# A change to a kernel

A Trainium2 kernel in raw Bass. Each change is traced through the code before it is run; then its result is given, and at the end why.

## The inputs

From the reference program:

~~~python
kernel_name = 'mk_xattn_seq_d1_seqx_r8_172d52'
_drawn_inputs = setup_inputs
def setup_inputs(seed: int=0):
    np.random.seed(seed)
    _w = jnp.asarray
    def _rec_inputs():
        import jax
        import jax.numpy as jnp
        _rk = jax.random.key(seed)
        x = 7.22e-05 + 1 * jax.random.normal(jax.random.fold_in(_rk, 1), (8, 100, 128), jnp.float32)
        _lenS = 100 - jax.random.randint(jax.random.fold_in(_rk, 7), (8,), 0, max(1, 100 // 4) + 1, jnp.int32)
        _lenS2 = 1444 - jax.random.randint(jax.random.fold_in(_rk, 8), (8,), 0, max(1, 1444 // 4) + 1, jnp.int32)
        _ctx_1024P = jax.random.normal(jax.random.fold_in(_rk, 11), (8, 16, 128), jnp.float32)
        _ctx_1024c = jax.random.dirichlet(jax.random.fold_in(_rk, 511), 0.3 * jnp.ones((16,), jnp.float32), (8, 1444))
        _ctx_1024t = jnp.einsum('bsk,bkd->bsd', _ctx_1024c, _ctx_1024P)
        _ctx_1024t = _ctx_1024t * jax.lax.rsqrt(jnp.mean(jnp.square(_ctx_1024t)) + 1e-12) * 0.953939
        ctx_1024 = 4.13588e-05 + 0.999923 * (_ctx_1024t + 0.3 * jax.random.normal(jax.random.fold_in(_rk, 611), (8, 1444, 128), jnp.float32))
        return (x, ctx_1024)
    x, ctx_1024 = _rec_inputs()
    def _L0_xattn_setup():
        import jax, jax.numpy as jnp
        import numpy as np
        N_HEAD, M_DIM, K_DIM, V_DIM = (16, 128, 64, 64)
        LN_EPS = 1e-05
        key = jax.random.key(seed)
        ks = jax.random.split(key, 10)
        B, L = (4, 256)
        q = jax.random.normal(ks[0], (B, L, M_DIM), dtype=jnp.float32)
        k = jax.random.normal(ks[1], (B, L, M_DIM), dtype=jnp.float32)
        v = jax.random.normal(ks[2], (B, L, M_DIM), dtype=jnp.float32)
        s = 1.0 / np.sqrt(M_DIM)
        W_qs = jax.random.normal(ks[3], (M_DIM, N_HEAD * K_DIM), dtype=jnp.float32) * s
        W_ks = jax.random.normal(ks[4], (M_DIM, N_HEAD * K_DIM), dtype=jnp.float32) * s
        W_vs = jax.random.normal(ks[5], (M_DIM, N_HEAD * V_DIM), dtype=jnp.float32) * s
        fc_w = jax.random.normal(ks[6], (N_HEAD * V_DIM, M_DIM), dtype=jnp.float32) * (1.0 / np.sqrt(N_HEAD * V_DIM))
        fc_b = jnp.zeros((M_DIM,), dtype=jnp.float32)
        ln_g = jnp.ones((M_DIM,), dtype=jnp.float32)
        ln_b = jnp.zeros((M_DIM,), dtype=jnp.float32)
        return {'q': q, 'k': k, 'v': v, 'W_qs': W_qs, 'W_ks': W_ks, 'W_vs': W_vs, 'fc_w': fc_w, 'fc_b': fc_b, 'ln_g': ln_g, 'ln_b': ln_b}
    _L0_xattn_all = _L0_xattn_setup()
    _L0_xattn_in = {k: v for k, v in _L0_xattn_all.items() if k in ('W_qs', 'W_ks', 'W_vs', 'fc_w', 'fc_b', 'ln_g', 'ln_b')}
    del _L0_xattn_all
    return {'x': x, 'ctx_1024': ctx_1024, 'L0_xattn_W_qs': _L0_xattn_in['W_qs'], 'L0_xattn_W_ks': _L0_xattn_in['W_ks'], 'L0_xattn_W_vs': _L0_xattn_in['W_vs'], 'L0_xattn_fc_w': _L0_xattn_in['fc_w'], 'L0_xattn_fc_b': _L0_xattn_in['fc_b'], 'L0_xattn_ln_g': _L0_xattn_in['ln_g'], 'L0_xattn_ln_b': _L0_xattn_in['ln_b']}
def setup_inputs(seed=0):
    import zlib
    import numpy as np
    out = dict(_drawn_inputs(seed))
    spreads = {'L0_xattn_fc_b': (0.0, 0.1), 'L0_xattn_ln_g': (1.0, 0.2), 'L0_xattn_ln_b': (0.0, 0.1)}
    factors = {}
    for name, (base, spread) in spreads.items():
        noise = np.random.default_rng([zlib.crc32(name.encode()), seed]).standard_normal(out[name].shape)
        drawn = base * np.exp(spread * noise) if base else spread * noise
        out[name] = jnp.asarray(drawn.astype(out[name].dtype))
    for name, factor in factors.items():
        out[name] = (out[name] * factor).astype(out[name].dtype)
    return out
~~~

## The kernel

This version passes the check below.

~~~python
from contextlib import ExitStack
import concourse.bass as bass
from concourse import mybir
F32 = mybir.dt.float32
F32R = mybir.dt.float32r
ALU = mybir.AluOpType
ACT = mybir.ActivationFunctionType
AX = mybir.AxisListType
P = 128
HEADS = 16
KD = 64
TEMPERATURE = float(KD) ** 0.5
LN_EPS = 1e-5
SLOTS = 12
CHUNKS = 3
CS = SLOTS // CHUNKS
QG = 4
RING = 5
TBANKS = 2
GROUPS = [range(0, 3), range(3, 6), range(6, 9), range(9, 13)]
NG = len(GROUPS)
SIDE = {1: [("rb_prev", 3)], 4: [("proj", 0), ("rb", 0), ("q", 0)], 5: [("ctxT", 0)], 6: [("ctxT", 1)],
        7: [("rb", 1), ("q", 1)], 8: [("ctxT", 2)], 10: [("rb", 2), ("q", 2)], 12: [("q", 3)]}
NEXT = ("q", "ctxT")
PREV = ("rb_prev", "proj")
def cross_attention(nc, x, ctx, w_q, w_k, w_v, fc_w, fc_b, ln_g, ln_b, out):
    B, Q, D = x.shape
    K = ctx.shape[1]
    V = fc_w.shape[1]
    ROWS = HEADS * Q
    TILES = -(-ROWS // P)
    PAIRS = HEADS * KD // P
    FULL, REST = divmod(K, SLOTS)
    assert D == P and V == P and Q <= P and REST == CS and TILES == GROUPS[-1].stop
    def keys_on(c):
        return FULL + 1 if c == 0 else FULL
    WIDTH = [CS * keys_on(c) for c in range(CHUNKS)]
    START = [sum(WIDTH[:c]) for c in range(CHUNKS)]
    assert sum(WIDTH) == K and max(WIDTH) <= 512
    def rows(t):
        return min(P, ROWS - P * t)
    def group_of(t):
        return next(g for g in range(NG) if t in GROUPS[g])
    def group_rows(g):
        return sum(rows(t) for t in GROUPS[g])
    NC = CHUNKS * TILES
    QBLOCKS = HEADS // QG
    QB = QG * Q
    def q_block_of(t):
        return (P * t + rows(t) - 1) // QB
    def step_entries(t):
        scores = [("s", t + 1, c) for c in range(CHUNKS)]
        side = [(kind, t, n) for kind, n in SIDE.get(t, [])]
        return side + scores if t == TILES - 1 else scores + side
    order = [e for t in range(TILES) for e in step_entries(t)]
    bank_of = {e: n % RING for n, e in enumerate(order)}
    if len(order) % RING == 1:
        bank_of[order[-1]] = 1
    early = ([("xT", n) for n in range(2)] + [("wqT", n) for n in range(2)] + [("wkT", n) for n in range(2)]
             + [("A", n) for n in range(4)] + [("ctxT", c) for c in range(CHUNKS)] + [("q", n) for n in range(4)]
             + [("s", 0, c) for c in range(CHUNKS)] + [("wvT", n) for n in range(2)] + [("M", n) for n in range(4)])
    early_bank = {e: n % RING for n, e in enumerate(early)}
    def copied(e):
        return sum(f[0] not in ("s", "q", "ctxT") for f in early[:early.index(e) + 1])
    with ExitStack() as stack:
        def sb(name, shape, dt=F32):
            return stack.enter_context(nc.sbuf_tensor(name, shape, dt))
        def sem(name):
            return stack.enter_context(nc.semaphore(name))
        ident = sb("ident", [P, P])
        one = sb("one", [P, 1, 1])
        ctx_in = sb("ctx_in", [P, SLOTS, P])
        ctx_hi = sb("ctx_hi", [P, SLOTS, P], F32R)
        ctx_lo = sb("ctx_lo", [P, SLOTS, P], F32R)
        ctxT_hi = sb("ctxT_hi", [P, 2, K], F32R)
        ctxT_lo = sb("ctxT_lo", [P, 2, K], F32R)
        q_hi = sb("q_hi", [P, TILES * P], F32R)
        q_lo = sb("q_lo", [P, TILES * P], F32R)
        weights = sb("weights", [P, 2, K])
        wt_hi = [sb(f"wt_hi{i}", [P, SLOTS, group_rows(2 + i)], F32R) for i in range(2)]
        wt_lo = [sb(f"wt_lo{i}", [P, SLOTS, group_rows(2 + i)], F32R) for i in range(2)]
        mx = sb("mx", [P, TILES, CHUNKS])
        neg_max = sb("neg_max", [P, TILES])
        row_sum = sb("row_sum", [P, TILES, CHUNKS])
        total = sb("total", [P, TILES])
        recip = sb("recip", [P, TILES])
        recip_rows = sb("recip_rows", [P, group_rows(NG - 1)])
        attended = sb("attended", [P, ROWS])
        A = sb("A", [P, HEADS, P])
        M = sb("M", [P, HEADS, P])
        xT = sb("xT", [P, B * Q])
        x_in = sb("x_in", [Q, B, P])
        x_res = sb("x_res", [Q, B, P])
        w_in = sb("w_in", [P, HEADS * KD])
        wk_in = sb("wk_in", [P, HEADS * KD])
        wT = sb("wT", [P, PAIRS, P])
        wkT = sb("wkT", [P, PAIRS, P])
        fc_in = sb("fc_in", [P, PAIRS, P])
        rows_in = sb("rows_in", [Q, 3, P])
        y = sb("y", [Q, P])
        y_sum, y_mean, squares = sb("y_sum", [Q, 1]), sb("y_mean", [Q, 1]), sb("squares", [Q, 1])
        centred = sb("centred", [Q, P])
        z = sb("z", [Q, B, P])
        var = sb("var", [Q, B])
        std = sb("std", [Q, B])
        rstd = sb("rstd", [Q, B])
        ring = [stack.enter_context(nc.psum_tensor(f"ring{i}", [P, 512], F32)) for i in range(RING)]
        tbank = [stack.enter_context(nc.psum_tensor(f"tbank{i}", [P, CS, P], F32)) for i in range(TBANKS)]
        pv = stack.enter_context(nc.psum_tensor("pv", [P, 512], F32))
        ident_zeroed, ident_ready = sem("ident_zeroed"), sem("ident_ready")
        filler_set = sem("filler_set")
        x_loaded, wq_loaded, wk_loaded, wv_loaded = sem("x_loaded"), sem("wq_loaded"), sem("wk_loaded"), sem("wv_loaded")
        fc_loaded, rows_loaded, ctx_loaded = sem("fc_loaded"), sem("rows_loaded"), sem("ctx_loaded")
        early_filled, early_copied = sem("early_filled"), sem("early_copied")
        x_res_ready = sem("x_res_ready")
        scores_ready = sem("scores_ready")
        chunk_max = sem("chunk_max")
        max_ready = sem("max_ready")
        exp_done = sem("exp_done")
        wt_ready = sem("wt_ready")
        wt_hi_done = sem("wt_hi_done")
        wt_lo_done = sem("wt_lo_done")
        pv_done = sem("pv_done")
        total_ready = sem("total_ready")
        recip_ready = sem("recip_ready")
        rb_ready = sem("rb_ready")
        rb_copied = sem("rb_copied")
        attended_done = sem("attended_done")
        q_ready, q_hi_done, q_lo_done = sem("q_ready"), sem("q_hi_done"), sem("q_lo_done")
        ctxT_ready, ctxT_hi_done, ctxT_lo_done = sem("ctxT_ready"), sem("ctxT_hi_done"), sem("ctxT_lo_done")
        ctx_hi_done, ctx_lo_done = sem("ctx_hi_done"), sem("ctx_lo_done")
        proj_ready = sem("proj_ready")
        y_ready, mean_ready, centred_ready = sem("y_ready"), sem("mean_ready"), sem("centred_ready")
        squares_ready, z_ready = sem("squares_ready"), sem("z_ready")
        var_ready, std_ready, rstd_ready, result_ready, stored = sem("var_ready"), sem("std_ready"), sem("rstd_ready"), sem("result_ready"), sem("stored")
        def batches(eng, body):
            body(0, True, False)
            with eng.Fori(1, B - 1) as b:
                body(b, False, False)
            body(B - 1, False, True)
        def in_batch(kind, first, last):
            return not (first and kind in PREV) and not (last and kind in NEXT)
        def side_work(t, first, last):
            return [(kind, n) for kind, n in SIDE.get(t, []) if in_batch(kind, first, last)]
        def there(e, first, last):
            if e[0] == "s":
                return not (last and e[1] == TILES)
            return in_batch(e[0], first, last)
        def read_out(e, b):
            kind, t, n = e
            if kind == "s":
                return exp_done, b * NC + (CHUNKS * t + n + 1)
            if kind == "q":
                return q_lo_done, b * QBLOCKS + (QBLOCKS + n + 1)
            if kind == "ctxT":
                return ctxT_lo_done, b * CHUNKS + (CHUNKS + n + 1)
            if kind == "proj":
                return y_ready, b
            return rb_copied, b * NG + (n + 1 - (NG if kind == "rb_prev" else 0))
        def early_read_out(e):
            if e[0] in ("s", "q", "ctxT"):
                n = e[2] if e[0] == "s" else e[1]
                return {"s": exp_done, "q": q_lo_done, "ctxT": ctxT_lo_done}[e[0]], n + 1
            return early_copied, copied(e)
        def bank_free(e, b, first, last):
            bank = bank_of[e]
            before = [f for f in order[:order.index(e)] if bank_of[f] == bank and there(f, first, last)]
            if before:
                return read_out(before[-1], b)
            if first:
                return early_read_out([f for f in early if early_bank[f] == bank][-1])
            return read_out([f for f in order if bank_of[f] == bank][-1], b - 1)
        block = stack.enter_context(nc.Block())
        def load_ctx(sp, b):
            sp.dma_start(ctx_in[0:FULL, :, :],
                         ctx[b, 0:SLOTS * FULL, :].rearrange("(p s) d -> p s d", s=SLOTS)).then_inc(ctx_loaded, 16)
            sp.dma_start(ctx_in[FULL:FULL + 1, 0:CS, :],
                         ctx[b, SLOTS * FULL:K, :].rearrange("(p s) d -> p s d", s=CS)).then_inc(ctx_loaded, 16)
        @block.sync
        def _(sp):
            sp.dma_start(x_in[:, :, :], x.rearrange("b q d -> q b d")).then_inc(x_loaded, 16)
            sp.dma_start(w_in[:, :], w_q).then_inc(wq_loaded, 16)
            load_ctx(sp, 0)
            sp.dma_start(fc_in[:, :, :], fc_w.rearrange("(n p) d -> p n d", p=P)).then_inc(fc_loaded, 16)
            sp.wait_ge(early_filled, copied(("wqT", 1)))
            sp.dma_start(w_in[:, :], w_v).then_inc(wv_loaded, 16)
            def body(b, first, last):
                if last:
                    return
                sp.wait_ge(ctx_lo_done, b * CHUNKS + CHUNKS)
                sp.wait_ge(ctxT_ready, b * CHUNKS + CHUNKS)
                load_ctx(sp, b + 1)
            batches(sp, body)
            sp.wait_ge(result_ready, B // 2)
            sp.dma_start(out[0:B // 2].rearrange("b q d -> q b d"), z[:, 0:B // 2, :]).then_inc(stored, 16)
            sp.wait_ge(result_ready, B)
            sp.dma_start(out[B // 2:B].rearrange("b q d -> q b d"), z[:, B // 2:B, :]).then_inc(stored, 16)
            sp.wait_ge(stored, 32)
        @block.gpsimd
        def _(pool):
            pool.memset(ident[:, :], 0.0).then_inc(ident_zeroed, 1)
            pool.wait_ge(ident_zeroed, 1)
            pool.affine_select(out=ident[:, :], in_=ident[:, :], compare_op=ALU.not_equal, fill=1.0, base=0,
                               pattern=[[-1, P]], channel_multiplier=1).then_inc(ident_ready, 1)
            pool.memset(one[:, :, :], 1.0).then_inc(filler_set, 1)
            for part in (q_hi, q_lo):
                pool.memset(part[:, ROWS:TILES * P].bitcast(F32), 0.0).then_inc(filler_set, 1)
            def body(b, first, last):
                if first:
                    pool.wait_ge(filler_set, 1)
                pool.wait_ge(ctx_loaded, b * 32 + 32)
                for c in range(CHUNKS):
                    part = (slice(0, keys_on(c)), slice(CS * c, CS * c + CS))
                    if not first:
                        pool.wait_ge(pv_done, b * NG * CHUNKS + (c + 1 - CHUNKS))
                    pool.tensor_tensor(ctx_hi[part], ctx_in[part],
                                       one[0:keys_on(c), :, :].broadcast_to([keys_on(c), CS, P]), ALU.mult).then_inc(ctx_hi_done, 1)
                    pool.wait_ge(ctx_hi_done, b * CHUNKS + c + 1)
                    pool.tensor_tensor(ctx_lo[part], ctx_in[part], ctx_hi[part].bitcast(F32), ALU.subtract)\
                        .then_inc(ctx_lo_done, 1)
                if first:
                    pool.wait_ge(x_loaded, 16)
                    pool.wait_ge(rows_loaded, 48)
                    pool.tensor_tensor(x_res[:, :, :], x_in[:, :, :],
                                       rows_in[:, 0:1, :].broadcast_to([Q, B, P]), ALU.add).then_inc(x_res_ready, 1)
            batches(pool, body)
        @block.tensor
        def _(pe):
            def scores(dst, parity, t, c):
                lhs = slice(P * t, P * t + P)
                keys = slice(START[c], START[c] + WIDTH[c])
                o = dst[:, 0:WIDTH[c]]
                pe.matmul(o, q_hi[:, lhs], ctxT_hi[:, parity, keys], start=True, stop=False)
                pe.matmul(o, q_hi[:, lhs], ctxT_lo[:, parity, keys], start=False, stop=False)
                pe.matmul(o, q_lo[:, lhs], ctxT_hi[:, parity, keys], start=False, stop=True).then_inc(scores_ready, 1)
            def transpose_ctx(dst, c):
                n = keys_on(c)
                for i in range(CS):
                    last = pe.transpose(dst[:, n * i:n * i + n], ctx_in[0:n, CS * c + i, :], ident[0:n, 0:n])
                last.then_inc(ctxT_ready, 1)
            def project_queries(dst, b, n):
                for i in range(QG):
                    last = pe.matmul(dst[:, Q * i:Q * i + Q], A[:, QG * n + i, :], xT[:, bass.ds(b * Q, Q)],
                                     start=True, stop=True)
                last.then_inc(q_ready, 1)
            pe.wait_ge(ident_ready, 1)
            for n, e in enumerate(early):
                dst = ring[early_bank[e]]
                if n >= RING:
                    pe.wait_ge(*early_read_out(early[n - RING]))
                kind = e[0]
                if kind == "xT":
                    pe.wait_ge(x_loaded, 16)
                    for i in range(B // 2):
                        last = pe.transpose(dst[:, Q * i:Q * i + Q], x_in[:, B // 2 * e[1] + i, :], ident[0:Q, 0:Q])
                elif kind in ("wqT", "wkT", "wvT"):
                    source, loaded = {"wqT": (w_in, wq_loaded), "wkT": (wk_in, wk_loaded), "wvT": (w_in, wv_loaded)}[kind]
                    pe.wait_ge(loaded, 16)
                    for i in range(4):
                        pair = 4 * e[1] + i
                        last = pe.transpose(dst[:, P * i:P * i + P], source[:, P * pair:P * pair + P], ident[:, :])
                elif kind in ("A", "M"):
                    pe.wait_ge(early_copied, copied(("wkT", 1) if kind == "A" else ("wvT", 1)))
                    if kind == "M":
                        pe.wait_ge(fc_loaded, 16)
                    right = wkT if kind == "A" else fc_in
                    for i in range(4):
                        h = 8 * (e[1] // 2) + 2 * i + e[1] % 2
                        half = slice(KD * (h % 2), KD * (h % 2) + KD)
                        last = pe.matmul(dst[:, P * i:P * i + P], wT[half, h // 2, :], right[half, h // 2, :],
                                         start=True, stop=True)
                elif kind == "ctxT":
                    pe.wait_ge(ctx_loaded, 32)
                    transpose_ctx(dst, e[1])
                elif kind == "q":
                    pe.wait_ge(early_copied, copied(("A", 2 * (e[1] // 2) + 1)))
                    project_queries(dst, 0, e[1])
                else:
                    pe.wait_ge(ctxT_lo_done, e[2] + 1)
                    pe.wait_ge(q_lo_done, 1)
                    pe.wait_ge(filler_set, 3)
                    scores(dst, 0, 0, e[2])
                if kind not in ("ctxT", "q", "s"):
                    last.then_inc(early_filled, 1)
            def body(b, first, last):
                def next_scores(t, c):
                    e = ("s", t + 1, c)
                    dst = ring[bank_of[e]]
                    pe.wait_ge(*bank_free(e, b, first, last))
                    ahead = t == TILES - 1
                    tile, at = (0, b + 1) if ahead else (t + 1, b)
                    if c == 0:
                        pe.wait_ge(q_lo_done, at * 4 + q_block_of(tile) + 1)
                    if ahead:
                        pe.wait_ge(ctxT_lo_done, at * CHUNKS + c + 1)
                    scores(dst, at % 2, tile, c)
                def transpose_weights(t, c):
                    k = CHUNKS * t + c
                    n = keys_on(c)
                    dst = tbank[k % TBANKS]
                    pe.wait_ge(exp_done, b * NC + k + 1)
                    if k >= TBANKS or not first:
                        pe.wait_ge(wt_lo_done, b * NC + (k - TBANKS + 1 if k >= TBANKS else -((NC - 1 - k) % TBANKS)))
                    for i in range(CS):
                        at = START[c] + n * i
                        done = pe.transpose(dst[0:n, i, :], weights[:, t % 2, at:at + n], ident[:, :])
                    done.then_inc(wt_ready, 1)
                def side(t, kind, n):
                    dst = ring[bank_of[kind, t, n]]
                    pe.wait_ge(*bank_free((kind, t, n), b, first, last))
                    if kind == "q":
                        project_queries(dst, b + 1, n)
                    elif kind == "ctxT":
                        pe.wait_ge(ctx_loaded, b * 32 + 64)
                        transpose_ctx(dst, n)
                    elif kind == "proj":
                        pe.wait_ge(attended_done, b * NG)
                        for h in range(HEADS):
                            done = pe.matmul(dst[0:Q, 0:V], attended[:, Q * h:Q * h + Q], M[:, h, :],
                                             start=(h == 0), stop=(h == HEADS - 1))
                        done.then_inc(proj_ready, 1)
                    else:
                        pe.wait_ge(recip_ready, b * NG + (n + 1 - (NG if kind == "rb_prev" else 0)))
                        spread(dst, n)
                def context_product(t):
                    g = group_of(t)
                    c = t - GROUPS[g].start
                    if c >= CHUNKS or (first and g == 0):
                        return
                    pending = g - 1 if g else NG - 1
                    group_number = b * NG + g - 1
                    ahead = b * NC + CHUNKS * (GROUPS[g].start - 1) + c + 1
                    pe.wait_ge(wt_lo_done, ahead)
                    if g == 1:
                        pe.wait_ge(ctx_lo_done, b * CHUNKS + c + 1)
                    if c == 0 and not (first and g == 1):
                        pe.wait_ge(attended_done, group_number)
                    product_chunk(pending, c)
                for t in range(TILES):
                    ahead = not (last and t == TILES - 1)
                    if t == TILES - 1:
                        for kind, n in side_work(t, first, last):
                            side(t, kind, n)
                    for c in range(CHUNKS):
                        if ahead:
                            next_scores(t, c)
                        transpose_weights(t, c)
                    if t < TILES - 1:
                        for kind, n in side_work(t, first, last):
                            side(t, kind, n)
                    context_product(t)
            def product_chunk(g, c):
                n = keys_on(c)
                w = group_rows(g)
                for s in range(CS * c, CS * c + CS):
                    hi, lo = wt_hi[g % 2][0:n, s, 0:w], wt_lo[g % 2][0:n, s, 0:w]
                    pe.matmul(pv[:, 0:w], ctx_hi[0:n, s, :], hi, start=(s == 0), stop=False)
                    pe.matmul(pv[:, 0:w], ctx_lo[0:n, s, :], hi, start=False, stop=False)
                    done = pe.matmul(pv[:, 0:w], ctx_hi[0:n, s, :], lo, start=False, stop=(s == SLOTS - 1))
                done.then_inc(pv_done, 1)
            def spread(dst, g):
                for i, t in enumerate(GROUPS[g]):
                    done = pe.transpose(dst[:, P * i:P * i + P], recip[:, t:t + 1].broadcast_to([P, P]), ident[:, :])
                done.then_inc(rb_ready, 1)
            batches(pe, body)
            pe.wait_ge(exp_done, B * NC)
            pe.wait_ge(y_ready, B - 1)
            pe.wait_ge(recip_ready, B * NG)
            spread(ring[0], NG - 1)
            for c in range(CHUNKS):
                pe.wait_ge(wt_lo_done, B * NC - CHUNKS + c + 1)
                if c == 0:
                    pe.wait_ge(attended_done, B * NG - 1)
                product_chunk(NG - 1, c)
            pe.wait_ge(attended_done, B * NG)
            for h in range(HEADS):
                done = pe.matmul(ring[1][0:Q, 0:V], attended[:, Q * h:Q * h + Q], M[:, h, :],
                                 start=(h == 0), stop=(h == HEADS - 1))
            done.then_inc(proj_ready, 1)
        @block.scalar
        def _(act):
            act.dma_start(wk_in[:, :], w_k).then_inc(wk_loaded, 16)
            for n, row in enumerate((fc_b, ln_g, ln_b)):
                act.dma_start(rows_in[:, n, :], row.rearrange("(a d) -> a d", a=1).broadcast_to([Q, P]))\
                  .then_inc(rows_loaded, 16)
            def exp_chunk(src, b, t, c):
                act.activation(weights[:, t % 2, START[c]:START[c] + WIDTH[c]], src[:, 0:WIDTH[c]], ACT.Exp,
                               bias=neg_max[:, t:t + 1], accum_out=row_sum[:, t, c:c + 1]).then_inc(exp_done, 1)
            def q_high(src, b, n):
                act.wait_ge(q_ready, b * 4 + n + 1)
                act.activation(q_hi[:, QB * n:QB * n + QB], src[:, 0:QB], ACT.Copy).then_inc(q_hi_done, 1)
            def ctxT_high(src, b, c):
                act.wait_ge(ctxT_ready, b * CHUNKS + c + 1)
                act.activation(ctxT_hi[:, b % 2, START[c]:START[c] + WIDTH[c]], src[:, 0:WIDTH[c]], ACT.Copy)\
                   .then_inc(ctxT_hi_done, 1)
            def rb_copy(src, b, g):
                act.wait_ge(rb_ready, b * NG + g + 1)
                w = group_rows(g)
                act.activation(recip_rows[:, 0:w], src[:, 0:w], ACT.Copy).then_inc(rb_copied, 1)
            for n, e in enumerate(early):
                src = ring[early_bank[e]]
                if e[0] == "q":
                    q_high(src, 0, e[1])
                elif e[0] == "ctxT":
                    ctxT_high(src, 0, e[1])
                elif e[0] == "s":
                    if e[2] == 0:
                        act.wait_ge(max_ready, 1)
                    exp_chunk(src, 0, 0, e[2])
            def body(b, first, last):
                for t in range(TILES):
                    g = group_of(t)
                    r = rows(t)
                    at = P * (t - GROUPS[g].start)
                    for c in range(CHUNKS):
                        k = CHUNKS * t + c
                        n = keys_on(c)
                        act.wait_ge(wt_ready, b * NC + k + 1)
                        if not (first and g < 2):
                            act.wait_ge(pv_done, (b * NG + (g - 2)) * CHUNKS + c + 1)
                        act.activation(wt_hi[g % 2][0:n, CS * c:CS * c + CS, at:at + r],
                                       tbank[k % TBANKS][0:n, :, 0:r], ACT.Copy).then_inc(wt_hi_done, 1)
                    if not (last and t == TILES - 1):
                        tile, bb = (0, b + 1) if t == TILES - 1 else (t + 1, b)
                        act.wait_ge(max_ready, bb * TILES + tile + 1)
                        for c in range(CHUNKS):
                            e = ("s", t + 1, c)
                            src = ring[bank_of[e]]
                            if tile == 0:
                                act.wait_ge(wt_ready, bb * NC + (c + 1 - CHUNKS))
                            exp_chunk(src, bb, tile, c)
                    for kind, n in side_work(t, first, last):
                        src = ring[bank_of[kind, t, n]]
                        if kind == "q":
                            q_high(src, b + 1, n)
                        elif kind == "ctxT":
                            ctxT_high(src, b + 1, n)
                        elif kind in ("rb", "rb_prev"):
                            bb = b if kind == "rb" else b - 1
                            if not (first and n == 0):
                                act.wait_ge(attended_done, bb * NG + n)
                            rb_copy(src, bb, n)
            batches(act, body)
            act.wait_ge(attended_done, B * NG - 1)
            rb_copy(ring[0], B - 1, NG - 1)
            act.wait_ge(var_ready, B)
            act.activation(std[:, :], var[:, :], ACT.Sqrt).then_inc(std_ready, 1)
        @block.vector
        def _(dve):
            def chunk_maximum(src, b, t, c):
                dve.wait_ge(scores_ready, b * NC + (CHUNKS * t + c + 1))
                dve.tensor_reduce(mx[:, t, c:c + 1], src[:, 0:WIDTH[c]], AX.X, ALU.max).then_inc(chunk_max, 1)
            def tile_maximum(b, t):
                dve.wait_ge(chunk_max, b * NC + CHUNKS * (t + 1))
                dve.tensor_reduce(neg_max[:, t:t + 1], mx[:, t, :], AX.X, ALU.max, negate=True)\
                   .then_inc(max_ready, 1)
            def q_low(src, b, n):
                part = slice(QB * n, QB * n + QB)
                dve.wait_ge(q_hi_done, b * 4 + n + 1)
                dve.tensor_tensor(q_lo[:, part], src[:, 0:QB], q_hi[:, part].bitcast(F32), ALU.subtract)\
                   .then_inc(q_lo_done, 1)
            def ctxT_low(src, b, c):
                part = slice(START[c], START[c] + WIDTH[c])
                dve.wait_ge(ctxT_hi_done, b * CHUNKS + c + 1)
                dve.tensor_tensor(ctxT_lo[:, b % 2, part], src[:, 0:WIDTH[c]],
                                  ctxT_hi[:, b % 2, part].bitcast(F32), ALU.subtract).then_inc(ctxT_lo_done, 1)
            def attend(b, g):
                w = group_rows(g)
                at = P * GROUPS[g].start
                dve.wait_ge(pv_done, (b * NG + g) * CHUNKS + CHUNKS)
                dve.wait_ge(rb_copied, b * NG + g + 1)
                dve.tensor_tensor(attended[:, at:at + w], pv[:, 0:w], recip_rows[:, 0:w], ALU.mult)\
                   .then_inc(attended_done, 1)
            def normalise(src, b, count):
                dve.wait_ge(proj_ready, count)
                dve.scalar_tensor_tensor(y[:, :], src[0:Q, 0:V], 1.0, x_res[:, b, :], ALU.mult, ALU.add,
                                         accum_out=y_sum[:, :]).then_inc(y_ready, 1)
                dve.wait_ge(y_ready, count)
                dve.tensor_scalar(y_mean[:, :], y_sum[:, :], 1.0 / V, None, ALU.mult).then_inc(mean_ready, 1)
                dve.wait_ge(mean_ready, count)
                dve.tensor_scalar(centred[:, :], y[:, :], y_mean[:, 0:1], None, ALU.subtract).then_inc(centred_ready, 1)
                dve.wait_ge(centred_ready, count)
                dve.scalar_tensor_tensor(y[:, :], centred[:, :], 1.0, centred[:, :], ALU.mult, ALU.mult,
                                         accum_out=squares[:, :]).then_inc(squares_ready, 1)
                dve.tensor_tensor(z[:, b, :], centred[:, :], rows_in[:, 1, :], ALU.mult).then_inc(z_ready, 1)
                dve.wait_ge(squares_ready, count)
                dve.tensor_scalar(var[:, bass.ds(b, 1)], squares[:, :], 1.0 / V, LN_EPS, ALU.mult, ALU.add)\
                   .then_inc(var_ready, 1)
            for n, e in enumerate(early):
                src = ring[early_bank[e]]
                if e[0] == "q":
                    q_low(src, 0, e[1])
                elif e[0] == "ctxT":
                    ctxT_low(src, 0, e[1])
                elif e[0] == "s":
                    chunk_maximum(src, 0, 0, e[2])
                    if e[2] == CHUNKS - 1:
                        tile_maximum(0, 0)
                else:
                    dve.wait_ge(early_filled, copied(e))
                    if e[0] == "xT":
                        w = B // 2 * Q
                        copy = dve.tensor_copy(xT[:, w * e[1]:w * e[1] + w], src[:, 0:w])
                    elif e[0] in ("A", "M"):
                        dst = A if e[0] == "A" else M
                        h = 8 * (e[1] // 2) + e[1] % 2
                        scale = 1.0 / TEMPERATURE if e[0] == "A" else 1.0
                        copy = dve.tensor_scalar(dst[:, h:h + 7:2, :], src[:, :].rearrange("p (h d) -> p h d", h=4),
                                                 scale, None, ALU.mult)
                    else:
                        dst = {"wqT": wT, "wkT": wkT, "wvT": wT}[e[0]]
                        copy = dve.tensor_copy(dst[:, 4 * e[1]:4 * e[1] + 4, :],
                                               src[:, :].rearrange("p (h d) -> p h d", h=4))
                    copy.then_inc(early_copied, 1)
            def body(b, first, last):
                for t in range(TILES):
                    g = group_of(t)
                    r = rows(t)
                    at = P * (t - GROUPS[g].start)
                    if t == GROUPS[g].start + CHUNKS and g == NG - 1:
                        attend(b, g - 1)
                    elif t == GROUPS[g].start and g > 1:
                        attend(b, g - 2)
                    elif t == GROUPS[1].start and not first:
                        attend(b - 1, NG - 1)
                    for c in range(CHUNKS):
                        if not (last and t == TILES - 1):
                            tile, bb = (0, b + 1) if t == TILES - 1 else (t + 1, b)
                            src = ring[bank_of["s", t + 1, c]]
                            chunk_maximum(src, bb, tile, c)
                            if c == CHUNKS - 1:
                                tile_maximum(bb, tile)
                        k = CHUNKS * t + c
                        n = keys_on(c)
                        hi = wt_hi[g % 2][0:n, CS * c:CS * c + CS, at:at + r]
                        dve.wait_ge(wt_hi_done, b * NC + k + 1)
                        dve.tensor_tensor(wt_lo[g % 2][0:n, CS * c:CS * c + CS, at:at + r],
                                          tbank[k % TBANKS][0:n, :, 0:r], hi.bitcast(F32), ALU.subtract)\
                           .then_inc(wt_lo_done, 1)
                    if t == GROUPS[g].stop - 1:
                        tiles = slice(GROUPS[g].start, GROUPS[g].stop)
                        dve.wait_ge(exp_done, b * NC + CHUNKS * GROUPS[g].stop)
                        dve.tensor_reduce(total[:, tiles], row_sum[:, tiles, :], AX.X, ALU.add).then_inc(total_ready, 1)
                        dve.wait_ge(total_ready, b * NG + g + 1)
                        dve.reciprocal(recip[:, tiles], total[:, tiles]).then_inc(recip_ready, 1)
                    for kind, n in side_work(t, first, last):
                        src = ring[bank_of[kind, t, n]]
                        if kind == "q":
                            q_low(src, b + 1, n)
                        elif kind == "ctxT":
                            ctxT_low(src, b + 1, n)
                        elif kind == "proj":
                            normalise(src, b - 1, b)
                if first:
                    dve.wait_ge(x_res_ready, 1)
            batches(dve, body)
            attend(B - 1, NG - 1)
            normalise(ring[1], B - 1, B)
            dve.wait_ge(z_ready, B)
            dve.wait_ge(std_ready, 1)
            dve.reciprocal(rstd[:, :], std[:, :]).then_inc(rstd_ready, 1)
            dve.wait_ge(rstd_ready, 1)
            for b in range(B):
                dve.scalar_tensor_tensor(z[:, b, :], z[:, b, :], rstd[:, b:b + 1], rows_in[:, 2, :],
                                         ALU.mult, ALU.add).then_inc(result_ready, 1)
_INS = ["x", "ctx_1024", "L0_xattn_W_qs", "L0_xattn_W_ks", "L0_xattn_W_vs", "L0_xattn_fc_w", "L0_xattn_fc_b",
        "L0_xattn_ln_g", "L0_xattn_ln_b"]
def kernel(**inputs):
    import numpy as _np
    import concourse.bacc as _bacc
    from concourse import mybir as _mybir
    from concourse.bass_utils import run_bass_kernel_spmd as _run
    nc = _bacc.Bacc("TRN2", target_bir_lowering=False, num_devices=1)
    arrays, args = {}, []
    for name in _INS:
        a = _np.ascontiguousarray(inputs[name])
        arrays[f"in_{name}_dram"] = a
        args.append(nc.dram_tensor(f"in_{name}_dram", a.shape, _mybir.dt.from_np(a.dtype), kind="ExternalInput").ap())
    shape = inputs["x"].shape
    args.append(nc.dram_tensor("out_0_dram", shape, _mybir.dt.float32, kind="ExternalOutput").ap())
    cross_attention(nc, *args)
    r = _run(nc, [arrays], core_ids=[0])
    return r.results[0]["out_0_dram"]
~~~

## The check

Each version is built for the chip and then run in the instruction-level simulator with its race detector on. The run must end, and the outputs must be finite and agree with the reference within bounds. A version can fail by a data race, a semaphore race, a deadlock, NaN or inf, wrong values, a read of memory that it has not written, or a refusal by the build. The simulator fills memory that was never written with NaN and refuses most reads of bytes that still belong to an earlier tile. The race detector takes semaphore waits and drains, with what follows from them, as order. Queue order serves between TensorE's matmuls and transposes, except in the row-tile case below; on another engine it does not order a compute instruction's write after an earlier compute instruction's read, whatever the distance. It also counts as data races, when nothing orders them, two engines on one PSUM bank and 32-partition quadrant, reads included; two matmuls from different row tiles of one tiling mode into one bank and quadrant; and two Pool instructions in which different Q7 cores both read or both write the same 16 partitions, the cores being counted from each operand's start partition. A wait on an engine's compute instruction covers its earlier compute instructions. Most reads of SBUF or PSUM bytes last written under another tensor's name are refused, padding included.

## Change 1, to the kernel above

~~~diff
--- before.py
+++ after.py
@@ -19,10 +19,10 @@
 TBANKS = 2
 GROUPS = [range(0, 3), range(3, 6), range(6, 9), range(9, 13)]
 NG = len(GROUPS)
-SIDE = {1: [("rb_prev", 3)], 4: [("proj", 0), ("rb", 0), ("q", 0)], 5: [("ctxT", 0)], 6: [("ctxT", 1)],
-        7: [("rb", 1), ("q", 1)], 8: [("ctxT", 2)], 10: [("rb", 2), ("q", 2)], 12: [("q", 3)]}
+SIDE = {3: [("q", 0)], 4: [("proj", 0)], 5: [("ctxT", 0)], 6: [("q", 1)], 8: [("ctxT", 1)], 9: [("q", 2)],
+        11: [("ctxT", 2)], 12: [("q", 3)]}
 NEXT = ("q", "ctxT")
-PREV = ("rb_prev", "proj")
+PREV = ("proj",)
 def cross_attention(nc, x, ctx, w_q, w_k, w_v, fc_w, fc_b, ln_g, ln_b, out):
     B, Q, D = x.shape
     K = ctx.shape[1]
@@ -53,9 +53,9 @@
         side = [(kind, t, n) for kind, n in SIDE.get(t, [])]
         return side + scores if t == TILES - 1 else scores + side
     order = [e for t in range(TILES) for e in step_entries(t)]
-    bank_of = {e: n % RING for n, e in enumerate(order)}
-    if len(order) % RING == 1:
-        bank_of[order[-1]] = 1
+    short = -len(order) % RING
+    rounds = [RING] * ((len(order) - short * (RING - 1)) // RING) + [RING - 1] * short
+    bank_of = dict(zip(order, [bank for r in rounds for bank in range(r)], strict=True))
     early = ([("xT", n) for n in range(2)] + [("wqT", n) for n in range(2)] + [("wkT", n) for n in range(2)]
              + [("A", n) for n in range(4)] + [("ctxT", c) for c in range(CHUNKS)] + [("q", n) for n in range(4)]
              + [("s", 0, c) for c in range(CHUNKS)] + [("wvT", n) for n in range(2)] + [("M", n) for n in range(4)])
@@ -68,6 +68,7 @@
         def sem(name):
             return stack.enter_context(nc.semaphore(name))
         ident = sb("ident", [P, P])
+        recip_line = nc.dram_tensor("recip_line", [NG, 512], F32, kind="Internal").ap()
         one = sb("one", [P, 1, 1])
         ctx_in = sb("ctx_in", [P, SLOTS, P])
         ctx_hi = sb("ctx_hi", [P, SLOTS, P], F32R)
@@ -123,8 +124,8 @@
         pv_done = sem("pv_done")
         total_ready = sem("total_ready")
         recip_ready = sem("recip_ready")
-        rb_ready = sem("rb_ready")
-        rb_copied = sem("rb_copied")
+        recip_stored = sem("recip_stored")
+        rows_spread = sem("rows_spread")
         attended_done = sem("attended_done")
         q_ready, q_hi_done, q_lo_done = sem("q_ready"), sem("q_hi_done"), sem("q_lo_done")
         ctxT_ready, ctxT_hi_done, ctxT_lo_done = sem("ctxT_ready"), sem("ctxT_hi_done"), sem("ctxT_lo_done")
@@ -154,9 +155,7 @@
                 return q_lo_done, b * QBLOCKS + (QBLOCKS + n + 1)
             if kind == "ctxT":
                 return ctxT_lo_done, b * CHUNKS + (CHUNKS + n + 1)
-            if kind == "proj":
-                return y_ready, b
-            return rb_copied, b * NG + (n + 1 - (NG if kind == "rb_prev" else 0))
+            return y_ready, b
         def early_read_out(e):
             if e[0] in ("s", "q", "ctxT"):
                 n = e[2] if e[0] == "s" else e[1]
@@ -184,12 +183,28 @@
             sp.dma_start(fc_in[:, :, :], fc_w.rearrange("(n p) d -> p n d", p=P)).then_inc(fc_loaded, 16)
             sp.wait_ge(early_filled, copied(("wqT", 1)))
             sp.dma_start(w_in[:, :], w_v).then_inc(wv_loaded, 16)
+            def spread_reciprocals(b, g):
+                w = group_rows(g)
+                full = w // P
+                start = GROUPS[g].start
+                sp.wait_ge(recip_ready, b * NG + g + 1)
+                sp.dma_start(recip_line[g, 0:P * full].rearrange("(t p) -> p t", p=P), recip[:, start:start + full])\
+                  .then_inc(recip_stored, 16)
+                if w > P * full:
+                    sp.dma_start(recip_line[g, P * full:w].rearrange("(p t) -> p t", t=1),
+                                 recip[0:w - P * full, start + full:start + full + 1]).then_inc(recip_stored, 16)
+                sp.wait_ge(recip_stored, b * 16 * (NG + 1) + 16 * (g + 1) + 16 * (w > P * full))
+                if g or not isinstance(b, int) or b:
+                    sp.wait_ge(attended_done, b * NG + g)
+                sp.dma_start(recip_rows[:, 0:w], recip_line[g:g + 1, 0:w].broadcast_to([P, w]))\
+                  .then_inc(rows_spread, 16)
             def body(b, first, last):
-                if last:
-                    return
-                sp.wait_ge(ctx_lo_done, b * CHUNKS + CHUNKS)
-                sp.wait_ge(ctxT_ready, b * CHUNKS + CHUNKS)
-                load_ctx(sp, b + 1)
+                if not last:
+                    sp.wait_ge(ctx_lo_done, b * CHUNKS + CHUNKS)
+                    sp.wait_ge(ctxT_ready, b * CHUNKS + CHUNKS)
+                    load_ctx(sp, b + 1)
+                for g in range(NG):
+                    spread_reciprocals(b, g)
             batches(sp, body)
             sp.wait_ge(result_ready, B // 2)
             sp.dma_start(out[0:B // 2].rearrange("b q d -> q b d"), z[:, 0:B // 2, :]).then_inc(stored, 16)
@@ -313,15 +328,9 @@
                     elif kind == "ctxT":
                         pe.wait_ge(ctx_loaded, b * 32 + 64)
                         transpose_ctx(dst, n)
-                    elif kind == "proj":
+                    else:
                         pe.wait_ge(attended_done, b * NG)
-                        for h in range(HEADS):
-                            done = pe.matmul(dst[0:Q, 0:V], attended[:, Q * h:Q * h + Q], M[:, h, :],
-                                             start=(h == 0), stop=(h == HEADS - 1))
-                        done.then_inc(proj_ready, 1)
-                    else:
-                        pe.wait_ge(recip_ready, b * NG + (n + 1 - (NG if kind == "rb_prev" else 0)))
-                        spread(dst, n)
+                        project_out(dst, 0, HEADS)
                 def context_product(t):
                     g = group_of(t)
                     c = t - GROUPS[g].start
@@ -358,25 +367,24 @@
                     pe.matmul(pv[:, 0:w], ctx_lo[0:n, s, :], hi, start=False, stop=False)
                     done = pe.matmul(pv[:, 0:w], ctx_hi[0:n, s, :], lo, start=False, stop=(s == SLOTS - 1))
                 done.then_inc(pv_done, 1)
-            def spread(dst, g):
-                for i, t in enumerate(GROUPS[g]):
-                    done = pe.transpose(dst[:, P * i:P * i + P], recip[:, t:t + 1].broadcast_to([P, P]), ident[:, :])
-                done.then_inc(rb_ready, 1)
+            def project_out(dst, h0, h1):
+                for h in range(h0, h1):
+                    done = pe.matmul(dst[0:Q, 0:V], attended[:, Q * h:Q * h + Q], M[:, h, :],
+                                     start=(h == 0), stop=(h == HEADS - 1))
+                if h1 == HEADS:
+                    done.then_inc(proj_ready, 1)
             batches(pe, body)
-            pe.wait_ge(exp_done, B * NC)
-            pe.wait_ge(y_ready, B - 1)
-            pe.wait_ge(recip_ready, B * NG)
-            spread(ring[0], NG - 1)
             for c in range(CHUNKS):
                 pe.wait_ge(wt_lo_done, B * NC - CHUNKS + c + 1)
                 if c == 0:
                     pe.wait_ge(attended_done, B * NG - 1)
                 product_chunk(NG - 1, c)
+            pe.wait_ge(exp_done, B * NC)
+            pe.wait_ge(y_ready, B - 1)
+            early_heads = P * GROUPS[-1].start // Q
+            project_out(ring[1], 0, early_heads)
             pe.wait_ge(attended_done, B * NG)
-            for h in range(HEADS):
-                done = pe.matmul(ring[1][0:Q, 0:V], attended[:, Q * h:Q * h + Q], M[:, h, :],
-                                 start=(h == 0), stop=(h == HEADS - 1))
-            done.then_inc(proj_ready, 1)
+            project_out(ring[1], early_heads, HEADS)
         @block.scalar
         def _(act):
             act.dma_start(wk_in[:, :], w_k).then_inc(wk_loaded, 16)
@@ -393,10 +401,6 @@
                 act.wait_ge(ctxT_ready, b * CHUNKS + c + 1)
                 act.activation(ctxT_hi[:, b % 2, START[c]:START[c] + WIDTH[c]], src[:, 0:WIDTH[c]], ACT.Copy)\
                    .then_inc(ctxT_hi_done, 1)
-            def rb_copy(src, b, g):
-                act.wait_ge(rb_ready, b * NG + g + 1)
-                w = group_rows(g)
-                act.activation(recip_rows[:, 0:w], src[:, 0:w], ACT.Copy).then_inc(rb_copied, 1)
             for n, e in enumerate(early):
                 src = ring[early_bank[e]]
                 if e[0] == "q":
@@ -435,14 +439,8 @@
                             q_high(src, b + 1, n)
                         elif kind == "ctxT":
                             ctxT_high(src, b + 1, n)
-                        elif kind in ("rb", "rb_prev"):
-                            bb = b if kind == "rb" else b - 1
-                            if not (first and n == 0):
-                                act.wait_ge(attended_done, bb * NG + n)
-                            rb_copy(src, bb, n)
             batches(act, body)
-            act.wait_ge(attended_done, B * NG - 1)
-            rb_copy(ring[0], B - 1, NG - 1)
+            act.activation(std[:, 0:1], one[0:Q, 0, :], ACT.Sqrt)
             act.wait_ge(var_ready, B)
             act.activation(std[:, :], var[:, :], ACT.Sqrt).then_inc(std_ready, 1)
         @block.vector
@@ -468,7 +466,7 @@
                 w = group_rows(g)
                 at = P * GROUPS[g].start
                 dve.wait_ge(pv_done, (b * NG + g) * CHUNKS + CHUNKS)
-                dve.wait_ge(rb_copied, b * NG + g + 1)
+                dve.wait_ge(rows_spread, b * NG * 16 + (g + 1) * 16)
                 dve.tensor_tensor(attended[:, at:at + w], pv[:, 0:w], recip_rows[:, 0:w], ALU.mult)\
                    .then_inc(attended_done, 1)
             def normalise(src, b, count):
@@ -512,6 +510,20 @@
                         copy = dve.tensor_copy(dst[:, 4 * e[1]:4 * e[1] + 4, :],
                                                src[:, :].rearrange("p (h d) -> p h d", h=4))
                     copy.then_inc(early_copied, 1)
+            def side_of_step_before(b, t, first, last):
+                if t == 0:
+                    if not first:
+                        for kind, n in side_work(TILES - 1, False, False):
+                            q_low(ring[bank_of[kind, TILES - 1, n]], b, n)
+                    return
+                for kind, n in side_work(t - 1, first, last):
+                    src = ring[bank_of[kind, t - 1, n]]
+                    if kind == "q":
+                        q_low(src, b + 1, n)
+                    elif kind == "ctxT":
+                        ctxT_low(src, b + 1, n)
+                    else:
+                        normalise(src, b - 1, b)
             def body(b, first, last):
                 for t in range(TILES):
                     g = group_of(t)
@@ -537,20 +549,14 @@
                         dve.tensor_tensor(wt_lo[g % 2][0:n, CS * c:CS * c + CS, at:at + r],
                                           tbank[k % TBANKS][0:n, :, 0:r], hi.bitcast(F32), ALU.subtract)\
                            .then_inc(wt_lo_done, 1)
+                        if c == 0:
+                            side_of_step_before(b, t, first, last)
                     if t == GROUPS[g].stop - 1:
                         tiles = slice(GROUPS[g].start, GROUPS[g].stop)
                         dve.wait_ge(exp_done, b * NC + CHUNKS * GROUPS[g].stop)
                         dve.tensor_reduce(total[:, tiles], row_sum[:, tiles, :], AX.X, ALU.add).then_inc(total_ready, 1)
                         dve.wait_ge(total_ready, b * NG + g + 1)
                         dve.reciprocal(recip[:, tiles], total[:, tiles]).then_inc(recip_ready, 1)
-                    for kind, n in side_work(t, first, last):
-                        src = ring[bank_of[kind, t, n]]
-                        if kind == "q":
-                            q_low(src, b + 1, n)
-                        elif kind == "ctxT":
-                            ctxT_low(src, b + 1, n)
-                        elif kind == "proj":
-                            normalise(src, b - 1, b)
                 if first:
                     dve.wait_ge(x_res_ready, 1)
             batches(dve, body)
~~~

### Trace

1. Hunks in order.
 - `SIDE`: the `rb` and `rb_prev` entries go. The q blocks sit at steps 3, 6, 9, 12, the ctxT chunks at 5, 8, 11, and proj at 4.
 - `PREV` loses `rb_prev`.
 - `bank_of`: rounds of five banks, then `short` rounds of four.
 - New DRAM tensor `recip_line` [4, 512]. Semaphores `recip_stored` and `rows_spread` replace `rb_ready` and `rb_copied`.
 - `read_out`: the rb case goes.
 - SP: `spread_reciprocals` runs four times per batch and writes `recip_rows`.
 - PE: `spread` goes, `project_out` is added, and the tail projection is split.
 - ACT: `rb_copy` goes; an early Sqrt is written into `std[:, 0:1]`.
 - DVE: `attend` waits on `rows_spread`. The side work moves to the next step, after its chunk 0.

2. Constants. Q=100, ROWS=1600, TILES=13, the last tile has 64 rows, FULL=120, WIDTH = 484, 480, 480, NC=39. Group widths are 384, 384, 384, 448, so `recip_line` rows of 512 hold them.

3. Bank map. There are 39 scores and 8 side entries, 47 in all. `short = -47 % 5 = 3`, and `rounds` = (47-12)//5 = 7 fives and 3 fours, 35+12 = 47, so `strict=True` is met. Positions: step 0 has 0-2, step 1 3-5, step 2 6-8, step 3 9-11 with q0 at 12, step 4 13-15 with proj at 16, step 5 17-19 with ctxT0 at 20, step 6 21-23 with q1 at 24, step 7 25-27, step 8 28-30 with ctxT1 at 31, step 9 32-34 with q2 at 35, step 10 36-38, step 11 39-41 with ctxT2 at 42. Step 12 puts side first: q3 at 43, scores 44-46. Banks of 35-38, 39-42 and 43-46 are each 0-3, so q3 has bank 0 and the ahead scores have banks 1, 2, 3.

4. SP counts. `recip_stored` gets 16 for each of groups 0-2 and 32 for group 3, 80 a batch. The wait `b*80 + 16*(g+1) + 16*(w > P*full)` asks 16, 32, 48, 80: exact each time, with nothing else in flight on it. `rows_spread` gets 64 a batch; `attend` asks `b*64 + (g+1)*16`, which matches.

5. Could the broadcast overwrite `recip_rows` still in use? `sp.wait_ge(attended_done, b * NG + g)` holds it until the previous attend. Rewriting `recip_line[g]` in the next batch follows that batch's `recip_ready`, which is later on DVE than the attend that waited on the older `rows_spread`. DVE overwriting `recip` is likewise after that wait. The DMA reading `recip_line` follows the full `recip_stored` count, as the Trainium skill's DMA page requires for a DMA that reads what an earlier one wrote.

6. Can SP be stuck ahead of the spreads? In batch b it waits for `ctx_lo_done` b*3+3, which needs chunk products of the previous last group at steps 0-2, and for `ctxT_ready` b*3+3, produced in the previous batch. Group 0's spread is needed by DVE only at step 6. No cycle there. The element-sized descriptors number a few hundred, far below 65,535.

7. Overwrites of q by the new SIDE. q0 covers columns 0-399 (tiles 0-3), filled at step 3 after tile 4's scores. q1 covers 400-799 (tiles to 6) at step 6 after tile 7. q2 covers 800-1199 (tiles to 9) at step 9 after tile 10. q3 is filled at step 12, when tile 12 was scored in step 11. The chain `q_ready`, `q_hi_done` carries that order to both writers.

8. DVE's delay in batch 0. q0 (bank 2) is read by `q_low` in step 4 after chunk 0; the next user of bank 2 is position 17 in step 5. q2 (bank 0) is read in step 10, and position 39 comes in step 11. ctxT2 (bank 3) is read in step 12 after chunk 0; position 46 is chunk 2 of step 12, and `ctxT_lo_done` for chunk 2 is waited there too. Each is released without needing a later PE instruction.

9. The wrap: q3, bank 0, position 43. Its only DVE reader is now in step 0 of the next batch: `if c == 0: side_of_step_before(...)`, after `chunk_maximum` and the `wt_lo` subtraction of chunk 0. Who takes bank 0 next? Entry ("s", 1, 0), position 0, in step 0 itself. `bank_free` finds `before` empty and `first` false, so it returns `read_out(q3, b - 1)` = `q_lo_done`, (b-1)*4 + (4+3+1) = 4b+4.

10. Numbers for b=1. `q_lo_done` has 4 from early, then q0, q1, q2 of batch 0 make 7. PE enters step 0 with `next_scores(0, 0)` and waits for 8. It has issued early's 3 and batch 0's 39 score groups, so `scores_ready` is 42.

11. DVE at b=1, t=0, c=0: `chunk_maximum(src, 1, 1, 0)` waits for `scores_ready` 39 + 3 + 0 + 1 = 43. The 43rd increment is the very score PE is holding. The `q_low` that brings `q_lo_done` to 8 lies behind this wait in DVE's queue. Could another place supply it? No DVE call of `q_low` for q3 runs at the end of batch 0: the old loop over `side_work(t, ...)` was removed, and step 12 calls the helper only for step 11's ctxT2. PE's wait also precedes `transpose_weights(0, 0)`, so DVE could not pass its `wt_hi_done` wait either. ACT has done `q_high` and then waits on `wt_ready`. The cycle is closed on every schedule.

12. Remaining places. The early Sqrt reads `one`, written by Pool long before. It writes `std[:, 0:1]`, then the full Sqrt writes the same column on ACT with no wait on the first write; that is a possible write-after-write question, but only at the kernel's tail. The split tail projection keeps start at h=0 and reads heads 0-10 (columns under 1100, within 1152), covered by `attended_done` B*NG-1. PSUM bank `ring[1]` is free after `exp_done` and `y_ready`.

13. Weighing. The wait cycle at step 0 of batch 1 is certain, and nothing in batch 0 was found to race. The tail's `std` rewrite is never reached. The forecast is a hang: PE waits for `q_lo_done` 8 while DVE waits for `scores_ready` 43.

Verdict before the run: it deadlocks (chance of passing: 3 in 100).

### Result

The version was refused by the build.

~~~text
ValueError: Your last dimension for recip_line ap.ap=[[1, 128], [128, 3]] isn't contiguous! This results in O(n) DMAs for 1 element each. Fix or silence with `dma_start(..., allow_slow_non_contiguous=True)` or `with nc.allow_non_contiguous_dma(reason=...)`, which add [1, 1] padding
  line 208, in _: batches(sp, body)
  line 138, in batches: body(0, True, False)
  line 207, in body: spread_reciprocals(b, g)
  line 191, in spread_reciprocals: sp.dma_start(recip_line[g, 0:P * full].rearrange("(t p) -> p t", p=P), recip[:, start:start + full])\
~~~

## Trying a fix

The refusal names `recip_line`: for g=0, `rearrange("(t p) -> p t", p=P)` gives `[[1, 128], [128, 3]]`, so the last dimension steps 128 elements. The change's first store in `spread_reciprocals` brings this about. The remainder store also moves single elements. A repair needs contiguous runs without silencing the check: store each partition's 3 or 4 reciprocals together, then let DVE pick every third or fourth element. Reordering on the DRAM read would only move the stride there. All 128 rows of tile 12 are defined by the zero filler, so `recip_rows` grows to 512 columns and one store suffices. Two later faults are mended too: the wait cycle of trace steps 9 to 11, by running q3's `q_low` in step 12, and step 12's unordered `std` rewrite.

~~~diff
--- before.py
+++ after.py
@@ -86,5 +86,5 @@
         total = sb("total", [P, TILES])
         recip = sb("recip", [P, TILES])
-        recip_rows = sb("recip_rows", [P, group_rows(NG - 1)])
+        recip_rows = sb("recip_rows", [P, P * len(GROUPS[-1])])
         attended = sb("attended", [P, ROWS])
         A = sb("A", [P, HEADS, P])
@@ -185,14 +185,11 @@
             sp.dma_start(w_in[:, :], w_v).then_inc(wv_loaded, 16)
             def spread_reciprocals(b, g):
-                w = group_rows(g)
-                full = w // P
+                count = len(GROUPS[g])
+                w = P * count
                 start = GROUPS[g].start
                 sp.wait_ge(recip_ready, b * NG + g + 1)
-                sp.dma_start(recip_line[g, 0:P * full].rearrange("(t p) -> p t", p=P), recip[:, start:start + full])\
+                sp.dma_start(recip_line[g, 0:w].rearrange("(p t) -> p t", t=count), recip[:, start:start + count])\
                   .then_inc(recip_stored, 16)
-                if w > P * full:
-                    sp.dma_start(recip_line[g, P * full:w].rearrange("(p t) -> p t", t=1),
-                                 recip[0:w - P * full, start + full:start + full + 1]).then_inc(recip_stored, 16)
-                sp.wait_ge(recip_stored, b * 16 * (NG + 1) + 16 * (g + 1) + 16 * (w > P * full))
+                sp.wait_ge(recip_stored, b * 16 * NG + 16 * (g + 1))
                 if g or not isinstance(b, int) or b:
                     sp.wait_ge(attended_done, b * NG + g)
@@ -441,5 +438,6 @@
                             ctxT_high(src, b + 1, n)
             batches(act, body)
-            act.activation(std[:, 0:1], one[0:Q, 0, :], ACT.Sqrt)
+            act.activation(std[:, 0:1], one[0:Q, 0, :], ACT.Sqrt).then_inc(std_ready, 1)
+            act.wait_ge(std_ready, 1)
             act.wait_ge(var_ready, B)
             act.activation(std[:, :], var[:, :], ACT.Sqrt).then_inc(std_ready, 1)
@@ -464,10 +462,12 @@
                                   ctxT_hi[:, b % 2, part].bitcast(F32), ALU.subtract).then_inc(ctxT_lo_done, 1)
             def attend(b, g):
-                w = group_rows(g)
-                at = P * GROUPS[g].start
+                count = len(GROUPS[g])
                 dve.wait_ge(pv_done, (b * NG + g) * CHUNKS + CHUNKS)
                 dve.wait_ge(rows_spread, b * NG * 16 + (g + 1) * 16)
-                dve.tensor_tensor(attended[:, at:at + w], pv[:, 0:w], recip_rows[:, 0:w], ALU.mult)\
-                   .then_inc(attended_done, 1)
+                for i, t in enumerate(GROUPS[g]):
+                    r = rows(t)
+                    done = dve.tensor_tensor(attended[:, P * t:P * t + r], pv[:, P * i:P * i + r],
+                                             recip_rows[:, i:i + count * (r - 1) + 1:count], ALU.mult)
+                done.then_inc(attended_done, 1)
             def normalise(src, b, count):
                 dve.wait_ge(proj_ready, count)
@@ -513,7 +513,4 @@
             def side_of_step_before(b, t, first, last):
                 if t == 0:
-                    if not first:
-                        for kind, n in side_work(TILES - 1, False, False):
-                            q_low(ring[bank_of[kind, TILES - 1, n]], b, n)
                     return
                 for kind, n in side_work(t - 1, first, last):
@@ -558,4 +555,7 @@
                         dve.wait_ge(total_ready, b * NG + g + 1)
                         dve.reciprocal(recip[:, tiles], total[:, tiles]).then_inc(recip_ready, 1)
+                    if t == TILES - 1:
+                        for kind, n in side_work(t, first, last):
+                            q_low(ring[bank_of[kind, t, n]], b + 1, n)
                 if first:
                     dve.wait_ge(x_res_ready, 1)
@@ -564,5 +564,5 @@
             normalise(ring[1], B - 1, B)
             dve.wait_ge(z_ready, B)
-            dve.wait_ge(std_ready, 1)
+            dve.wait_ge(std_ready, 2)
             dve.reciprocal(rstd[:, :], std[:, :]).then_inc(rstd_ready, 1)
             dve.wait_ge(rstd_ready, 1)
~~~

Both sides of the store now end in a step of 1, and `recip_stored` gains 64 a batch, matching its wait. DVE reads element `count*p + i`, the reciprocal of row p in tile i; `attended_done` rises once, on the last product. Running `q_low` in step 12 supplies count 8 before batch 1 needs it. The risks are 256 more SBUF bytes per partition, about 2 KiB under the limit, and a fault in paths not yet run. Passing is likelier than not. Chance of passing: 80 in 100.

The patched version passed the check.

The pass confirms that the build takes the contiguous stores and that the check finds no deadlock or race in the whole; the patched version was not run on a chip. The patch cures the refusal and keeps the DMA spread. It gives up q3's delay into the next batch's step 0. Moving `q_low` and ordering the `std` rewrite were never run apart, so calling both "later faults" rests on the code.

## Why change 1 failed

In raw Bass the builder rejects a DMA view whose last dimension is not contiguous unless a flag permits it. The Trainium skill's page on DMA says why this matters: such a view lowers to one descriptor per element and should be rearranged. Before the change no DMA carried reciprocals: `spread` transposed them into PSUM and ACT copied them out, while views such as `"b q d -> q b d"` kept the contiguous `d` last.

On a chip. The build refuses this version, so no program exists and nothing reaches a chip.

The trace in hindsight. Step 6 went wrong. It wrote "The element-sized descriptors number a few hundred, far below 65,535", so it saw the one-element runs but tested them only against a queue limit. It assumed that the builder accepts the pattern.

Steps 9 to 11 still hold by the code, though no run showed that hang. The build stopped first, so step 13 ranked it wrongly. The patched version does not have the cycle: DVE runs `q_low` for q3 at the end of step 12, before the next batch's first `chunk_maximum`. The `std[:, 0:1]` rewrite of step 12 is now ordered by a wait on `std_ready`; whether the check would have refused it without that wait is not shown.

To carry over. When a change adds a DMA with a rearranged or strided view, write out the view's step and count pairs and check that the last dimension steps by one before counting semaphores. A last dimension of step 128 and count 3 was refused by this build.
